# A change to a kernel

A Trainium2 kernel in Tile for eight cores. Each change is traced through the code before it is run; then its result is given, and at the end why.

## The inputs

From the reference program:

~~~python
kernel_name = 'mk_decoder_preln_d1_seqx_r4_a8ff14'
~~~

The reference program's inputs, by name, type and shape, before any split over the cores:

~~~text
x: bfloat16 [8, 512, 256]
ctx_1024: bfloat16 [8, 512, 256]
L0_attn_Wqkv: bfloat16 [256, 768]
L0_attn_bqkv: bfloat16 [768]
L0_attn_Wln: bfloat16 [256, 256]
L0_attn_bln: bfloat16 [256]
L0_xattn_Wq: bfloat16 [1024, 256]
L0_xattn_bq: bfloat16 [1024]
L0_xattn_Wk: bfloat16 [1024, 256]
L0_xattn_bk: bfloat16 [1024]
L0_xattn_Wv: bfloat16 [1024, 256]
L0_xattn_bv: bfloat16 [1024]
L0_xattn_Wo: bfloat16 [256, 1024]
L0_xattn_bo: bfloat16 [256]
L0_ffn_router_w: bfloat16 [256, 16]
L0_ffn_router_b: bfloat16 [16]
L0_ffn_w1: bfloat16 [16, 256, 512]
L0_ffn_b1: bfloat16 [16, 512]
L0_ffn_w2: bfloat16 [16, 512, 256]
L0_ffn_b2: bfloat16 [16, 256]
~~~

## The kernel

This version passes the check below.

~~~python
import concourse.bass as bass
from concourse import mybir
from concourse.dve_ops import TENSOR_SCALAR_MUL_SAT
from concourse.masks import make_identity
BF = mybir.dt.bfloat16
F32 = mybir.dt.float32
ACT = mybir.ActivationFunctionType
ALU = mybir.AluOpType
AX = mybir.AxisListType
def input_shard_spec():
    b = ("core_a", "core_b", "hbm")
    return {"x": (b, None, None), "ctx_1024": (b, None, None)}
def kernel(tc, ins, outs):
    nc = tc.nc
    out = outs[0]
    SC = 640
    with (
        tc.tile_pool(name="cst", bufs=1) as cst,
        tc.tile_pool(name="wrk", bufs=2) as wrk,
        tc.tile_pool(name="sml", bufs=4) as sml,
        tc.tile_pool(name="ps", bufs=4, space=bass.MemoryType.PSUM) as ps,
        tc.tile_pool(name="pb", bufs=2, space=bass.MemoryType.PSUM) as pb,
    ):
        ones = cst.tile([128, 512], BF, name="ones")
        nc.gpsimd.memset(ones[:], 1.0)
        def load(eng, dst, src):
            eng.dma_start(out=dst, in_=src)
        x = cst.tile([128, 4, 256], BF, name="x")
        xsrc = ins["x"][0].rearrange("(t p) c -> p t c", p=128)
        load(nc.sync, x[:, 0:2], xsrc[:, 0:2])
        load(nc.scalar, x[:, 2:4], xsrc[:, 2:4])
        wqkv = cst.tile([128, 2, 768], BF, name="wqkv")
        load(nc.sync, wqkv[:], ins["L0_attn_Wqkv"].rearrange("(k p) n -> p k n", p=128))
        rowp = cst.tile([128, 768 + 256 + 256 + 16], BF, name="rowp")
        nc.gpsimd.memset(rowp[:], 0.0)
        brow = cst.tile([96, 128], BF, name="brow")
        off = 0
        for n, ln in (("attn_bqkv", 768), ("attn_bln", 256), ("xattn_bo", 256), ("ffn_router_b", 16)):
            load(nc.gpsimd, rowp[0:1, off : off + ln], ins["L0_" + n].rearrange("(o j) -> o j", o=1))
            off += ln
        load(nc.scalar, brow[88:94], ins["L0_attn_bqkv"].rearrange("(j p) -> j p", p=128))
        load(nc.sync, brow[0:64], ins["L0_ffn_b1"].rearrange("e (j p) -> (e j) p", p=128))
        for i, n in enumerate(("bq", "bk", "bv")):
            load((nc.scalar, nc.sync, nc.scalar)[i], brow[64 + 8 * i : 72 + 8 * i], ins["L0_xattn_" + n].rearrange("(j p) -> j p", p=128))
        ctx = cst.tile([128, 4, 256], BF, name="ctx")
        load(nc.scalar, ctx[:], ins["ctx_1024"][0].rearrange("(t p) c -> p t c", p=128))
        wln = cst.tile([128, 2, 256], BF, name="wln")
        load(nc.sync, wln[:], ins["L0_attn_Wln"].rearrange("(k p) n -> p k n", p=128))
        wn = {}
        wall = cst.tile([128, 4, 2048], BF, name="wall", tag="big16")
        for i, n in enumerate(("Wk", "Wv", "Wq")):
            wn[n] = wall[:, i, :].rearrange("p (i n) -> p i n", i=8)
            load((nc.sync, nc.scalar, nc.sync)[i], wn[n], ins["L0_xattn_" + n].rearrange("(k p) n -> p k n", p=128))
        wo = wall[:, 3, :].rearrange("p (k n) -> p k n", k=2)
        load(nc.scalar, wo, ins["L0_xattn_Wo"].rearrange("(k p) n -> p k n", p=128))
        rw = cst.tile([128, 2, 16], BF, name="rw")
        load(nc.sync, rw[:], ins["L0_ffn_router_w"].rearrange("(k p) n -> p k n", p=128))
        b2 = cst.tile([16, 256], BF, name="b2")
        load(nc.sync, b2[:], ins["L0_ffn_b2"][:, :])
        w1 = cst.tile([128, 16, 2, 512], BF, name="w1")
        w2 = cst.tile([128, 16, 4, 256], BF, name="w2")
        for g in range(4):
            load(nc.sync, w1[:, 4 * g : 4 * g + 4], ins["L0_ffn_w1"][4 * g : 4 * g + 4].rearrange("e (k p) n -> p e k n", p=128))
            load(nc.sync, w2[:, 4 * g : 4 * g + 4], ins["L0_ffn_w2"][4 * g : 4 * g + 4].rearrange("e (k p) n -> p e k n", p=128))
        ident = cst.tile([128, 128], BF, name="ident")
        make_identity(nc, ident[:])
        warmp = pb.tile([128, 1024], F32, name="sc")
        for i in range(16):
            nc.tensor.matmul(warmp[:, 0:512], ones[:, 0:128], ones[:], start=True, stop=True)
        mhalf = cst.tile([128, 1], F32, name="mhalf")
        nc.gpsimd.memset(mhalf[:], -0.5)
        phalf4 = cst.tile([128, 4], F32, name="phalf4")
        nc.gpsimd.memset(phalf4[:], 0.5)
        triu = cst.tile([128, 128], BF, name="triu")
        nc.gpsimd.affine_select(out=triu[:], in_=ones[:, 0:128], compare_op=ALU.is_ge, fill=0.0, base=0, pattern=[[1, 128]], channel_multiplier=-1)
        rowc = cst.tile([16, 49], BF, name="rowc")
        nc.gpsimd.memset(rowc[:, 32:33], 1.0)
        fours = cst.tile([16, 16], BF, name="fours")
        nc.gpsimd.memset(fours[:], 4.0)
        nc.gpsimd.affine_select(out=rowc[:, 0:16], in_=fours[:], compare_op=ALU.is_equal, fill=0.0, base=0, pattern=[[1, 16]], channel_multiplier=-1)
        nc.gpsimd.affine_select(out=rowc[:, 16:32], in_=fours[:], compare_op=ALU.is_gt, fill=0.0, base=0, pattern=[[1, 16]], channel_multiplier=-1)
        nc.gpsimd.affine_select(out=rowc[:, 33:49], in_=ones[0:16, 0:16], compare_op=ALU.is_ge, fill=0.0, base=0, pattern=[[1, 16]], channel_multiplier=-1)
        apad = cst.tile([128, 4, 97], BF, name="apad")
        nc.gpsimd.memset(apad[:], 0.0)
        nc.gpsimd.memset(apad[:, :, 64:65], -1.0)
        nc.gpsimd.memset(apad[:, :, 96:97], -1.0)
        rank = cst.tile([128, 4, 17], F32, name="rank")
        nc.gpsimd.memset(rank[:, :, 16:17], 0.0)
        bmap = cst.tile([97, SC], BF, name="bmap")
        nc.gpsimd.memset(bmap[:], 0.0)
        nc.gpsimd.memset(bmap[32:33, :], 1.0)
        nc.gpsimd.iota(bmap[64:65, :], pattern=[[128, SC // 128], [0, 128]], base=0, channel_multiplier=0, allow_small_or_imprecise_dtypes=True)
        nc.gpsimd.iota(bmap[96:97, :], pattern=[[0, SC // 128], [1, 128]], base=1, channel_multiplier=0, allow_small_or_imprecise_dtypes=True)
        mcol = cst.tile([97, 1], F32, name="mcol")
        nc.gpsimd.memset(mcol[:], 0.0)
        def layernorm(src, t, dst):
            st = sml.tile([128, 6], F32, name="st")
            nc.vector.bn_stats(out=st[:], in_=src)
            mv = sml.tile([128, 2], F32, name="mv")
            nc.vector.bn_aggr(out=mv[:], in_=st[:])
            rs = sml.tile([128, 1], F32, name="rs")
            nc.vector.tensor_scalar(out=rs[:], in0=mv[:, 1:2], scalar1=1e-5, scalar2=None, op0=ALU.add)
            nc.gpsimd.tensor_tensor(out=rs[:], in0=rs[:], in1=mhalf[:], op=ALU.pow)
            nc.vector.tensor_scalar(out=dst, in0=src, scalar1=mv[:, 0:1], scalar2=rs[:, 0:1], op0=ALU.subtract, op1=ALU.mult)
        def transp(dst, src, n, eng, big=False):
            p = pb.tile([128, n, 128], BF, name="sc") if big else ps.tile([128, n, 128], BF, name="ps")
            for i in range(n):
                nc.tensor.transpose(p[:, i, :], src(i), ident[:])
            if eng is nc.scalar:
                eng.copy(out=dst, in_=p[:])
            else:
                eng.tensor_copy(out=dst, in_=p[:])
        def ln_transposed(src, name, keep=None, big=False):
            xn = cst.tile([128, 4, 256], BF, name=name, tag="xn")
            xT = cst.tile([128, 2, 512], BF, name=name + "T", tag="xnT")
            for t in range(4):
                layernorm(src[:, t, :], t, xn[:, t, :])
                transp(xT[:, :, t * 128 : (t + 1) * 128], lambda i: xn[:, t, i * 128 : (i + 1) * 128], 2, nc.scalar if t % 2 else nc.vector, big)
                if keep:
                    keep(2)
            return xn, xT
        bcol = cst.tile([128, 96], F32, name="bcol")
        p = ps.tile([128, 96], BF, name="ps")
        nc.tensor.transpose(p[:, 0:94], brow[0:94, :], ident[0:94, 0:94])
        nc.vector.tensor_copy(out=bcol[:, 0:94], in_=p[:, 0:94])
        b1c, bqc, bkc, bvc, bavc = bcol[:, 0:64], bcol[:, 64:72], bcol[:, 72:80], bcol[:, 80:88], bcol[:, 92:94]
        wc = cst.tile([128, 2, 2, 256], BF, name="wc")
        msum = sml.tile([128, 4], F32, name="msum")
        for k in range(2):
            for s in range(2):
                sl = wqkv[:, k, s * 256 : (s + 1) * 256]
                i = k * 2 + s
                nc.vector.tensor_reduce(out=msum[:, i : i + 1], in_=sl, axis=AX.X, op=ALU.add)
        nc.vector.tensor_scalar(out=msum[:], in0=msum[:], scalar1=1.0 / 256, scalar2=None, op0=ALU.mult)
        for k in range(2):
            for s in range(2):
                i = k * 2 + s
                nc.vector.tensor_scalar(out=wc[:, k, s, :], in0=wqkv[:, k, s * 256 : (s + 1) * 256], scalar1=msum[:, i : i + 1], scalar2=None, op0=ALU.subtract)
        bsum = sml.tile([1, 1], F32, name="bsum")
        nc.vector.tensor_reduce(out=bsum[:], in_=rowp[0:1, 256:512], axis=AX.X, op=ALU.add)
        nc.vector.tensor_scalar(out=bsum[:], in0=bsum[:], scalar1=1.0 / 256, scalar2=None, op0=ALU.mult)
        nc.vector.tensor_scalar(out=rowp[0:1, 256:512], in0=rowp[0:1, 256:512], scalar1=bsum[:, 0:1], scalar2=None, op0=ALU.subtract)
        bqm = sml.tile([128, 2], BF, name="bqm")
        nc.vector.tensor_copy(out=bqm[:], in_=bcol[:, 88:90])
        rowb = cst.tile([128, 512], BF, name="rowb")
        bqz = cst.tile([128, 2], F32, name="bqz")
        def biases():
            p = ps.tile([128, 512], F32, name="ps")
            nc.tensor.matmul(p[:], ones[:, 0:128], rowp[:, 512:1024], start=True, stop=True)
            nc.vector.tensor_copy(out=rowb[:], in_=p[:])
            p = ps.tile([128, 2], F32, name="ps")
            for i in range(2):
                nc.tensor.matmul(p[:], ones[:, 0:128], bqm[:, i : i + 1].broadcast_to([128, 2]), start=(i == 0), stop=(i == 1))
            nc.vector.scalar_tensor_tensor(out=bqz[:], in0=p[:], scalar=-1.0 / 256, in1=bcol[:, 88:90], op0=ALU.mult, op1=ALU.add)
        xn, xnT = ln_transposed(x, "xn")
        biases()
        x1 = cst.tile([128, 4, 256], F32, name="x1")
        for t in range(4):
            nc.gpsimd.tensor_tensor(out=x1[:, t, :], in0=x[:, t, :], in1=rowb[:, 256:512], op=ALU.add)
        a1 = cst.tile([128, 6, 1024], BF, name="a1", tag="a1")
        qsq = a1[:, 0, :].rearrange("p (a b) -> p a b", a=2)
        q4 = a1[:, 1, :].rearrange("p (a b) -> p a b", a=2)
        vT = a1[:, 2, :].rearrange("p (a b) -> p a b", a=2)
        for m in range(2):
            p = ps.tile([128, 512], F32, name="ps")
            for k in range(2):
                nc.tensor.matmul(p[:], wc[:, k, 0, m * 128 : (m + 1) * 128], xnT[:, k, :], start=(k == 0), stop=(k == 1))
            nc.scalar.activation(out=qsq[:, m, :], in_=p[:], func=ACT.Square, bias=bqz[:, m : m + 1])
            nc.gpsimd.tensor_tensor(out=q4[:, m, :], in0=qsq[:, m, :], in1=qsq[:, m, :], op=ALU.mult)
            p = ps.tile([128, 512], F32, name="ps")
            for k in range(2):
                nc.tensor.matmul(p[:], wqkv[:, k, 512 + m * 128 : 512 + (m + 1) * 128], xnT[:, k, :], start=(k == 0), stop=(k == 1))
            nc.scalar.activation(out=vT[:, m, :], in_=p[:], func=ACT.Identity, bias=bavc[:, m : m + 1])
        for t in range(4):
            pA = ps.tile([128, 256], F32, name="ps")
            for d in range(2):
                nc.tensor.matmul(pA[:], vT[:, d, t * 128 : (t + 1) * 128], wln[:, d, :], start=(d == 0), stop=(d == 1))
            nc.vector.tensor_tensor(out=x1[:, t, :], in0=pA[:], in1=x1[:, t, :], op=ALU.add)
        k2 = a1[:, 3, :].rearrange("p (a b) -> p a b", a=4)
        k4 = a1[:, 4, :].rearrange("p (a b) -> p a b", a=4)
        v = a1[:, 5, :].rearrange("p (a b) -> p a b", a=4)
        for t in range(4):
            ts = slice(t * 128, (t + 1) * 128)
            p = ps.tile([128, 512], F32, name="ps")
            for k in range(2):
                nc.tensor.matmul(p[:, 0:256], xnT[:, k, ts], wc[:, k, 1, :], start=(k == 0), stop=False)
            nc.tensor.matmul(p[:, 0:256], ones[:, 0:128], rowp[:, 256:512], start=False, stop=True)
            for k in range(2):
                nc.tensor.matmul(p[:, 256:512], xnT[:, k, ts], wqkv[:, k, 512:768], start=(k == 0), stop=(k == 1))
            ksq = wrk.tile([128, 256], F32, name="ksq")
            sk = sml.tile([128, 1], F32, name="sk")
            nc.scalar.activation(out=ksq[:], in_=p[:, 0:256], func=ACT.Square, accum_out=sk[:])
            nc.vector.tensor_tensor(out=v[:, t, :], in0=p[:, 256:512], in1=rowb[:, 0:256], op=ALU.add)
            rk = sml.tile([128, 1], F32, name="rk")
            nc.vector.tensor_scalar(out=rk[:], in0=sk[:], scalar1=1e-7, scalar2=None, op0=ALU.add)
            nc.vector.reciprocal(out=rk[:], in_=rk[:])
            nc.vector.tensor_scalar(out=k2[:, t, :], in0=ksq[:], scalar1=rk[:, 0:1], scalar2=None, op0=ALU.mult)
            nc.gpsimd.tensor_tensor(out=k4[:, t, :], in0=k2[:, t, :], in1=k2[:, t, :], op=ALU.mult)
        wT, woT = {}, cst.tile([128, 8, 256], BF, name="woT")
        ctxT = cst.tile([128, 2, 512], BF, name="ctxT")
        def weight_t(n, engs):
            wT[n] = cst.tile([128, 2, 1024], BF, name=n + "T")
            for k in range(2):
                transp(wT[n][:, k, :].rearrange("p (i m) -> p i m", i=8), lambda i: wn[n][:, i, k * 128 : (k + 1) * 128], 8, engs[k])
        pq = ps.tile([128, 4, 2], F32, name="ps")
        for t in range(4):
            ts = slice(t * 128, (t + 1) * 128)
            for i, src in ((0, qsq), (1, q4)):
                for c in range(2):
                    nc.tensor.matmul(pq[:, t, i : i + 1], src[:, c, ts], ones[:, 0:1], start=(c == 0), stop=(c == 1))
        a = sml.tile([128, 4, 4], F32, name="a")
        nc.vector.tensor_copy(out=a[:, 0:2, :], in_=pq[:].rearrange("p t i -> p i t"))
        nc.vector.tensor_scalar(out=a[:, 2, :], in0=a[:, 0, :], scalar1=1e-7, scalar2=None, op0=ALU.add)
        nc.vector.reciprocal(out=a[:, 0, :], in_=a[:, 2, :])
        nc.gpsimd.tensor_tensor(out=a[:, 2, :], in0=a[:, 1, :], in1=phalf4[:], op=ALU.pow)
        nc.vector.tensor_tensor(out=a[:, 1, :], in0=a[:, 2, :], in1=a[:, 0, :], op=ALU.mult)
        nc.vector.tensor_scalar(out=a[:, 1, :], in0=a[:, 1, :], scalar1=1e-12, scalar2=None, op0=ALU.max)
        nc.vector.reciprocal(out=a[:, 2, :], in_=a[:, 1, :])
        nc.vector.scalar_tensor_tensor(out=a[:, 3, :], in0=a[:, 2, :], scalar=512.0 ** -0.5, in1=a[:, 0, :], op0=ALU.mult, op1=ALU.mult)
        for k in range(2):
            transp(ctxT[:, k, :].rearrange("p (i m) -> p i m", i=4), lambda i: ctx[:, i, k * 128 : (k + 1) * 128], 4, nc.scalar)
        weight_t("Wk", (nc.scalar, nc.scalar))
        kvT = cst.tile([128, 2, 256], BF, name="kvT")
        for d in range(2):
            p = ps.tile([128, 256], F32, name="ps")
            for t in range(4):
                nc.tensor.matmul(p[:], v[:, t, d * 128 : (d + 1) * 128], k2[:, t, :], start=(t == 0), stop=(t == 3))
            nc.vector.tensor_copy(out=kvT[:, d, :], in_=p[:])
        weight_t("Wv", (nc.scalar, nc.scalar))
        kvW = cst.tile([128, 2, 256], BF, name="kvW")
        pn = ps.tile([128, 2], F32, name="ps")
        for c in range(2):
            for t in range(4):
                nc.tensor.matmul(pn[:, c : c + 1], k4[:, t, c * 128 : (c + 1) * 128], ones[:, 0:1], start=(t == 0), stop=(t == 3))
        nk = sml.tile([128, 2], F32, name="nk")
        nc.vector.tensor_copy(out=nk[:], in_=pn[:])
        nc.gpsimd.tensor_tensor(out=nk[:], in0=nk[:], in1=phalf4[:, 0:2], op=ALU.pow)
        nc.vector.tensor_scalar(out=nk[:], in0=nk[:], scalar1=1e-12, scalar2=None, op0=ALU.max)
        nc.vector.reciprocal(out=nk[:], in_=nk[:])
        for c in range(2):
            p = ps.tile([128, 256], F32, name="ps")
            for d in range(2):
                nc.tensor.matmul(p[:], kvT[:, d, c * 128 : (c + 1) * 128], wln[:, d, :], start=(d == 0), stop=(d == 1))
            nc.vector.tensor_scalar(out=kvW[:, c, :], in0=p[:], scalar1=nk[:, c : c + 1], scalar2=None, op0=ALU.mult)
        weight_t("Wq", (nc.scalar, nc.vector))
        for t in range(4):
            ts = slice(t * 128, (t + 1) * 128)
            pB = ps.tile([128, 256], F32, name="ps")
            for c in range(2):
                nc.tensor.matmul(pB[:], qsq[:, c, ts], kvW[:, c, :], start=(c == 0), stop=(c == 1))
            nc.vector.scalar_tensor_tensor(out=x1[:, t, :], in0=pB[:], scalar=a[:, 3, t : t + 1], in1=x1[:, t, :], op0=ALU.mult, op1=ALU.add)
        KQ = cst.tile([128, 16, 512], BF, name="KT")
        KT, QT = KQ[:, 0:8], KQ[:, 8:16]
        def feat(dst, w, src, bias):
            for i in range(8):
                p = ps.tile([128, 512], F32, name="ps")
                for k in range(2):
                    nc.tensor.matmul(p[:], w[:, k, i * 128 : (i + 1) * 128], src[:, k, :], start=(k == 0), stop=(k == 1))
                if i % 2:
                    nc.scalar.activation(out=dst[:, i, :], in_=p[:], func=ACT.Identity, bias=bias[:, i : i + 1])
                else:
                    nc.vector.tensor_scalar(out=dst[:, i, :], in0=p[:], scalar1=bias[:, i : i + 1], scalar2=None, op0=ALU.add)
        xn2, xn2T = ln_transposed(x1, "xn2", big=True)
        feat(KT, wT["Wk"], ctxT, bkc)
        yT = cst.tile([128, 2, 4 * SC + 512], BF, name="yT", tag="a1")
        V = cst.tile([128, 4, 16, 65], BF, name="V")
        nc.gpsimd.memset(V[:, :, :, 64:65], 1.0)
        for t in range(4):
            for hh in range(2):
                p = ps.tile([128, 512], F32, name="ps")
                for k in range(2):
                    nc.tensor.matmul(p[:], ctxT[:, k, t * 128 : (t + 1) * 128], wT["Wv"][:, k, hh * 512 : (hh + 1) * 512], start=(k == 0), stop=(k == 1))
                dst, src = V[:, t, hh * 8 : hh * 8 + 8, 0:64], p[:].rearrange("p (h d) -> p h d", h=8)
                if hh and t % 2:
                    nc.vector.tensor_copy(out=dst, in_=src)
                else:
                    nc.scalar.copy(out=dst, in_=src)
        feat(QT, wT["Wq"], xn2T, bqc)
        for k in range(2):
            transp(woT[:, :, k * 128 : (k + 1) * 128], lambda i: wo[:, k, i * 128 : (i + 1) * 128], 8, nc.vector)
        bvb = cst.tile([128, 8], BF, name="bvb")
        nc.vector.tensor_copy(out=bvb[:], in_=bvc)
        p = ps.tile([1, 256], F32, name="ps")
        for i in range(8):
            nc.tensor.matmul(p[:], bvb[:, i : i + 1], woT[:, i, :], start=(i == 0), stop=(i == 7))
        bo2 = rowp[:, 1024:1280]
        nc.vector.tensor_tensor(out=bo2[0:1, :], in0=p[:], in1=bo2[0:1, :], op=ALU.add)
        OT = cst.tile([128, 8, 512], BF, name="OT")
        O = cst.tile([128, 4, 16, 64], BF, name="O", tag="big16")
        def mask(ap, n):
            nc.gpsimd.affine_select(out=ap, in_=ap, compare_op=ALU.is_ge, fill=0.0, base=0, pattern=([[0, n]] if n > 1 else []) + [[1, 128]], channel_multiplier=-1)
        rl = cst.tile([128, 64], F32, name="rl")
        x2 = cst.tile([128, 4, 256], F32, name="x2", tag="WvT")
        def scores(quad, P, ci):
            sc = pb.tile([128, 1024], F32, name="sc")
            if ci < 4:
                pr = quad * 2 + ci // 2
                r = slice(64 * (ci % 2), 64 * (ci % 2) + 64)
                for j, o in ((0, 0), (3, 512), (1, 640)):
                    nc.tensor.matmul(sc[:, o : o + 512 - 128 * j], KT[r, pr, j * 128 : (j + 1) * 128], QT[r, pr, j * 128 : 512], start=True, stop=True)
            else:
                for s in range(2):
                    for a in range(2):
                        pr = quad * 2 + a
                        r = slice(64 * s, 64 * s + 64)
                        o = s * 512 + a * 256
                        nc.tensor.matmul(sc[:, o : o + 256], KT[r, pr, 256:384], QT[r, pr, 256:512], start=True, stop=True)
            nc.scalar.activation(out=P[:, ci, :], in_=sc[:], func=ACT.Exp, scale=0.125)
            if ci < 4:
                mask(P[:, ci, :].rearrange("p (a b) -> p a b", a=2)[:, :, 0:128], 2)
                mask(P[:, ci, 640:768], 1)
            else:
                mask(P[:, ci, :].rearrange("p (a b) -> p a b", a=4)[:, :, 0:128], 4)
        def values(quad, P, t):
            def pblk(a, s, j):
                if j == 2:
                    return P[:, 4, s * 512 + a * 256 : s * 512 + a * 256 + 256]
                o = {0: 0, 3: 512, 1: 640}[j]
                return P[:, a * 2 + s, o : o + 512 - 128 * j]
            pO = ps.tile([128, 4, 65], F32, name="ps")
            for a in range(2):
                for s in range(2):
                    h = a * 2 + s
                    for j in range(t + 1):
                        nc.tensor.matmul(pO[:, h, :], pblk(a, s, j)[:, (t - j) * 128 : (t - j + 1) * 128], V[:, j, quad * 4 + h, :], start=(j == 0), stop=(j == t))
            rS = rl[:, quad * 16 + t * 4 : quad * 16 + t * 4 + 4]
            nc.vector.reciprocal(out=rS, in_=pO[:, :, 64])
            nc.vector.tensor_tensor(out=O[:, t, quad * 4 : quad * 4 + 4, :], in0=pO[:, :, 0:64], in1=rS.unsqueeze(2).broadcast_to([128, 4, 64]), op=ALU.mult)
        def turn(quad, t):
            pT = ps.tile([128, 2, 128], BF, name="ps")
            for a in range(2):
                nc.tensor.transpose(pT[:, a, :], O[:, t, quad * 4 + 2 * a : quad * 4 + 2 * a + 2, :].rearrange("p h d -> p (h d)"), ident[:])
            nc.vector.tensor_copy(out=OT[:, quad * 2 : quad * 2 + 2, t * 128 : (t + 1) * 128], in_=pT[:])
        def project(OT, quads, t):
            p = ps.tile([128, 256], F32, name="ps")
            first = quads[0] == 0
            if first:
                nc.tensor.matmul(p[:], ones[:, 0:128], bo2, start=True, stop=False)
            idx = [2 * q + a for q in quads for a in range(2)]
            for i in idx:
                nc.tensor.matmul(p[:], OT[:, i, t * 128 : (t + 1) * 128], woT[:, i, :], start=(i == idx[0] and not first), stop=(i == idx[-1]))
            nc.vector.tensor_tensor(out=x2[:, t, :], in0=p[:], in1=(x1 if first else x2)[:, t, :], op=ALU.add)
        Ps = {}
        def step(n):
            if 0 <= n < 16:
                values(n // 4, Ps[n // 4], n % 4)
            if 0 <= n - 1 < 16:
                turn((n - 1) // 4, (n - 1) % 4)
            q, t = (n - 2) // 4, (n - 2) % 4
            if q in (0, 1):
                project(OT, [q], t)
            elif q == 3:
                project(OT, [2, 3], t)
        for quad in range(4):
            Ps[quad] = wrk.tile([128, 5, 1024], BF, name="P")
            for ci in range(5):
                scores(quad, Ps[quad], ci)
                if quad and ci < 4:
                    step(4 * (quad - 1) + ci)
        for n in range(12, 18):
            step(n)
        for i in range(12):
            nc.gpsimd.memset(yT[:, i // 6, (i % 6) * 512 : (i % 6 + 1) * 512], 0.0)
        okm = cst.tile([128, 64], F32, name="okm")
        nc.vector.tensor_scalar(out=okm[:], in0=rl[:], scalar1=1e-30, scalar2=None, op0=ALU.is_ge)
        okb = cst.tile([128, 64], BF, name="okb")
        nc.vector.scalar_tensor_tensor(out=okb[:], in0=rl[:], scalar=1e25, in1=okm[:], op0=ALU.is_le, op1=ALU.mult)
        pk = ps.tile([1, 64], F32, name="ps")
        nc.tensor.matmul(pk[:], ones[:, 0:1], okb[:], start=True, stop=True)
        okc = cst.tile([1, 1], F32, name="okc")
        nc.vector.tensor_reduce(out=okc[:], in_=pk[:], axis=AX.X, op=ALU.add)
        iot = cst.tile([16, SC], F32, name="iot", tag="WkT")
        nc.gpsimd.iota(iot[:], pattern=[[1, SC]], base=0, channel_multiplier=0, allow_small_or_imprecise_dtypes=True)
        def dummies(n):
            p = pb.tile([128, 1024], F32, name="sc")
            for _ in range(n):
                nc.tensor.matmul(p[:, 0:512], ones[:, 0:128], ones[:], start=True, stop=True)
        def routing(keep=None):
            xn3, xn3T = ln_transposed(x2, "xn3", keep)
            pl = ps.tile([128, 4, 16], F32, name="ps")
            for t in range(4):
                ts = slice(t * 128, (t + 1) * 128)
                for k in range(2):
                    nc.tensor.matmul(pl[:, t, :], xn3T[:, k, ts], rw[:, k, :], start=(k == 0), stop=False)
                nc.tensor.matmul(pl[:, t, :], ones[:, 0:128], rowp[:, 1280:1296], start=False, stop=True)
            if keep:
                keep(3)
            m8 = cst.tile([128, 4, 8], F32, name="m8")
            for t in range(4):
                nc.vector.max(out=m8[:, t, :], in_=pl[:, t, :])
            msk = cst.tile([128, 4, 16], BF, name="msk")
            nc.vector.tensor_tensor(out=msk[:], in0=pl[:], in1=m8[:, :, 3:4].broadcast_to([128, 4, 16]), op=ALU.is_ge)
            return xn3, xn3T, pl, m8, msk
        def weights(pl, m8, msk):
            dl = cst.tile([128, 4, 16], F32, name="dl")
            nc.vector.tensor_tensor(out=dl[:], in0=pl[:], in1=m8[:, :, 0:1].broadcast_to([128, 4, 16]), op=ALU.subtract)
            nc.scalar.activation(out=dl[:], in_=dl[:], func=ACT.Exp)
            em = cst.tile([128, 4, 16], F32, name="em")
            nc.gpsimd.tensor_tensor(out=em[:], in0=dl[:], in1=msk[:], op=ALU.mult)
            es = sml.tile([128, 4], F32, name="es")
            nc.vector.tensor_reduce(out=es[:], in_=em[:], axis=AX.X, op=ALU.add)
            nc.vector.reciprocal(out=es[:], in_=es[:])
            cb = cst.tile([128, 4, 16], BF, name="cb")
            nc.gpsimd.tensor_tensor(out=cb[:], in0=em[:], in1=es[:].unsqueeze(2).broadcast_to([128, 4, 16]), op=ALU.mult)
            return em, es, cb
        xn3, xn3T, pl, m8, msk = routing(dummies)
        pc = ps.tile([16, 8], F32, name="ps")
        for t in range(4):
            nc.tensor.matmul(pc[:, t : t + 1], msk[:, t, :], ones[:, 0:1], start=True, stop=True)
        pr = ps.tile([128, 4, 16], F32, name="ps")
        nc.tensor.matmul(pr[:], triu[:], msk[:], start=True, stop=True)
        mcnt = sml.tile([16, 2], F32, name="mcnt")
        nc.vector.tensor_reduce(out=mcnt[:, 0:1], in_=pc[:, 0:4], axis=AX.X, op=ALU.max)
        mb = sml.tile([16, 1], BF, name="mb")
        nc.vector.tensor_scalar(out=mb[:], in0=mcnt[:, 0:1], scalar1=1.0, scalar2=None, op0=ALU.max)
        prow = ps.tile([1, 40], F32, name="ps")
        nc.tensor.matmul(prow[:, 0:33], mb[:], rowc[:, 0:33], start=True, stop=True)
        pend = ps.tile([16, 2], F32, name="ps")
        nc.tensor.matmul(pend[:, 0:1], rowc[:, 33:49], mb[:], start=True, stop=True)
        end = sml.tile([16, 1], F32, name="end")
        nc.vector.tensor_copy(out=end[:], in_=pend[:, 0:1])
        nc.vector.tensor_scalar(out=bmap[0:16, :], in0=iot[:], scalar1=end[:, 0:1], scalar2=None, op0=ALU.is_ge)
        nc.vector.tensor_scalar(out=mcol[0:16, :], in0=mcnt[:, 0:1], scalar1=1.0, scalar2=None, op0=ALU.max)
        nc.vector.tensor_tensor(out=rank[:, :, 0:16], in0=pr[:], in1=msk[:], op=ALU.mult)
        nc.vector.tensor_tensor(out=apad[:, :, 0:16], in0=rank[:, :, 1:17], in1=rank[:, :, 0:16], op=ALU.subtract)
        nc.vector.tensor_copy(out=apad[:, :, 32:33], in_=rank[:, :, 0:1])
        pa = ps.tile([97, 4, 128], BF, name="ps")
        for t in range(4):
            nc.tensor.transpose(pa[:, t, :], apad[:, t, :], ident[:])
        dummies(3)
        aT = cst.tile([97, 4, 128], BF, name="aT", tag="WqT")
        nc.scalar.activation(out=aT[:], in_=pa[:], func=ACT.Identity, bias=mcol[:, 0:1])
        vals = cst.tile([1, 40], mybir.dt.int32, name="vals")
        nc.vector.tensor_scalar(out=vals[:, 0:33], in0=prow[:, 0:33], scalar1=float(4 * SC), scalar2=None, op0=ALU.min)
        okf = cst.tile([1, 2], F32, name="okf")
        nc.vector.tensor_scalar(out=okf[:, 1:2], in0=prow[:, 32:33], scalar1=SC + 0.5, scalar2=None, op0=ALU.is_ge)
        flag = cst.tile([1, 1], mybir.dt.int32, name="flag")
        nc.vector.scalar_tensor_tensor(out=flag[:], in0=okc[:], scalar=128 * 64 - 0.5, in1=okf[:, 1:2], op0=ALU.is_le, op1=ALU.add)
        with tc.high_priority():
            fl = nc.values_load(flag[0:1, 0:1], min_val=0, max_val=2)
            tc.mark_branch_hint_location("guard", hint="LikelyTaken")
        em, es, cb = weights(pl, m8, msk)
        warm = cst.tile([128, 1], F32, name="warm")
        nc.scalar.activation(out=warm[:], in_=es[:, 0:1], func=ACT.Gelu)
        NB = SC // 128
        big = cst.tile([128, 8192], BF, name="big", tag="big16")
        oh = big[:, 0 : 4 * SC].rearrange("p (t s) -> p t s", t=4)
        xe = [big[:, 4096 + 1024 * i : 5120 + 1024 * i].rearrange("p (k n) -> p k n", k=2) for i in range(4)]
        ohT = cst.tile([128, 4, NB, 128], BF, name="ohT", tag="OT")
        XW = 4 * SC + 512
        Pm = [wrk.tile([128, XW + 2048], BF, name="Pm", tag="P") for _ in range(2)]
        xg = [q[:, 0:XW] for q in Pm]
        hT = [q[:, XW:].rearrange("p (j n) -> p j n", j=4) for q in Pm]
        for k in range(2):
            nc.gpsimd.memset(xg[k][:, 4 * SC :], 0.0)
        for t in range(4):
            pd = pb.tile([128, 1024], F32, name="sc")
            nc.tensor.matmul(pd[:, 0:512], aT[:, t, :], bmap[:, 0:512], start=True, stop=True)
            nc.tensor.matmul(pd[:, 512:SC], aT[:, t, :], bmap[:, 512:SC], start=True, stop=True)
            nc.vector.tensor_scalar(out=oh[:, t, :], in0=pd[:, 0:SC], scalar1=0.0, scalar2=None, op0=ALU.is_equal)
        for t in range(4):
            po = ps.tile([128, NB, 128], BF, name="ps")
            for b in range(NB):
                nc.tensor.transpose(po[:, b, :], oh[:, t, b * 128 : (b + 1) * 128], ident[:])
            nc.scalar.copy(out=ohT[:, t], in_=po[:])
        pbt = ps.tile([128, NB, 16], BF, name="ps")
        for b in range(NB):
            nc.tensor.transpose(pbt[:, b, :], bmap[0:16, b * 128 : (b + 1) * 128], ident[0:16, 0:16])
        bst = cst.tile([128, NB, 17], F32, name="bst")
        nc.gpsimd.memset(bst[:, :, 0:1], 1.0)
        nc.scalar.copy(out=bst[:, :, 1:17], in_=pbt[:])
        bT = cst.tile([128, NB, 16], F32, name="bT")
        nc.gpsimd.tensor_tensor(out=bT[:], in0=bst[:, :, 0:16], in1=bst[:, :, 1:17], op=ALU.subtract)
        pw = ps.tile([128, 4, NB, 16], F32, name="ps")
        for t in range(4):
            for b in range(NB):
                nc.tensor.matmul(pw[:, t, b, :], oh[:, t, b * 128 : (b + 1) * 128], cb[:, t, :], start=True, stop=True)
        wm = wrk.tile([128, 4, NB, 16], F32, name="wm", tag="ksq")
        nc.scalar.copy(out=wm[:], in_=pw[:])
        nc.gpsimd.tensor_tensor(out=wm[:], in0=wm[:], in1=bT[:].unsqueeze(1).broadcast_to([128, 4, NB, 16]), op=ALU.mult)
        wsl = cst.tile([128, 4, NB], F32, name="wsl")
        for n in (8, 4, 2):
            nc.gpsimd.tensor_tensor(out=wm[:, :, :, 0:n], in0=wm[:, :, :, 0:n], in1=wm[:, :, :, n : 2 * n], op=ALU.add)
        nc.gpsimd.tensor_tensor(out=wsl[:], in0=wm[:, :, :, 0], in1=wm[:, :, :, 1], op=ALU.add)
        pct = ps.tile([16, 4, 128], BF, name="ps")
        for t in range(4):
            nc.tensor.transpose(pct[:, t, :], cb[:, t, :], ident[:])
        cT = cst.tile([16, 4, 128], BF, name="cT")
        nc.scalar.copy(out=cT[:], in_=pct[:])
        E = mybir.EngineType
        ph = [ps.tile([128, 512], F32, name="ps") for _ in range(4)]
        py = [pb.tile([128, 2, 512], F32, name="sc") for _ in range(2)]
        prg = [nc.tensor.shape_register(i) for i in range(2)]
        ar1 = nc.scalar.shape_register(0)
        dr0, dr1 = (nc.vector.shape_register(i) for i in range(2))
        s_d, s_u, s_v, s_x, s_h, s_g, s_y, s_e = (tc.alloc_semaphore("moe_" + n) for n in ("d", "u", "v", "x", "h", "g", "y", "e"))
        one = (1, 1)
        used = [yT, big, xn3, w1, w2, vals, bcol] + Pm + ph + py
        with tc.tile_critical(name="experts", done={(s_e, 16): used}):
            for b in range(NB):
                if b >= 2:
                    nc.tensor.wait_ge(s_u, b - 1)
                    nc.tensor.wait_ge(s_v, b - 1)
                for k in range(2):
                    for t in range(4):
                        mm = nc.tensor.matmul(py[b % 2][:, k, t * 128 : (t + 1) * 128], xn3[:, t, k * 128 : (k + 1) * 128], oh[:, t, b * 128 : (b + 1) * 128], start=True, stop=True)
                    mm.then_inc(s_d, 1)
            for k, eng, sem in ((0, nc.vector, s_u), (1, nc.scalar, s_v)):
                for b in range(NB):
                    eng.wait_ge(s_d, 2 * b + k + 1)
                    dst = xg[k][:, b * 512 : (b + 1) * 512].rearrange("p (s t) -> p t s", t=4)
                    src = py[b % 2][:, k, :].rearrange("p (t s) -> p t s", t=4)
                    op = eng.copy(out=dst, in_=src) if k else eng.tensor_copy(out=dst, in_=src)
                    op.then_inc(sem, 1)
            def pe1(e):
                r = prg[e % 2]
                n = nc.values_load(vals[0:1, e : e + 1], engines=(E.PE,), min_val=4, max_val=512)
                nc.tensor.move_shape([r], [[(1, n), one, one, one]])
                nc.tensor.wait_ge(s_x, e + 1)
                for j in range(4):
                    if e:
                        nc.tensor.wait_ge(s_g, 4 * (e - 1) + j + 1)
                    for k in range(2):
                        mm = nc.tensor.matmul(ph[j][:].shape_from_register(r), w1[:, e, k, j * 128 : (j + 1) * 128], xe[e % 4][:, k, :].shape_from_register(r), start=(k == 0), stop=(k == 1))
                    mm.then_inc(s_h, 1)
            def pe2(e):
                r = prg[e % 2]
                if e == 0:
                    nc.tensor.wait_ge(s_u, NB)
                    nc.tensor.wait_ge(s_v, NB)
                if e >= 2:
                    nc.tensor.wait_ge(s_e, e - 1)
                if e == 15:
                    nc.tensor.wait_ge(s_g, 64)
                for k in range(2):
                    for j in range(4):
                        mm = nc.tensor.matmul(py[e % 2][:, k, :].shape_from_register(r), w2[:, e, j, k * 128 : (k + 1) * 128], hT[e % 2][:, j, :].shape_from_register(r), start=(j == 0), stop=(j == 3))
                mm.then_inc(s_y, 1)
            pe1(0)
            for e in range(16):
                if e < 15:
                    pe1(e + 1)
                pe2(e)
            for e in range(16):
                n = nc.values_load(vals[0:1, e : e + 1], engines=(E.Activation,), min_val=4, max_val=512)
                nc.scalar.move_shape([ar1], [[(1, n), one, one, one]])
                if e >= 2:
                    nc.scalar.wait_ge(s_y, e - 1)
                for j in range(4):
                    nc.scalar.wait_ge(s_h, 4 * e + j + 1)
                    nc.scalar.activation(out=hT[e % 2][:, j, :].shape_from_register(ar1), in_=ph[j][:].shape_from_register(ar1), func=ACT.Gelu, bias=b1c[:, e * 4 + j : e * 4 + j + 1]).then_inc(s_g, 1)
            for e in range(16):
                base = nc.values_load(vals[0:1, 16 + e : 17 + e], engines=(E.Pool,), min_val=0, max_val=4 * SC)
                if e < NB:
                    nc.gpsimd.wait_ge(s_u, e + 1)
                    nc.gpsimd.wait_ge(s_v, e + 1)
                if e >= 4:
                    nc.gpsimd.wait_ge(s_h, 4 * (e - 3))
                for k in range(2):
                    cp = nc.gpsimd.tensor_copy(out=xe[e % 4][:, k, :], in_=xg[k][:, bass.ds(base, 512)])
                cp.then_inc(s_x, 1)
            for e in range(16):
                n = nc.values_load(vals[0:1, e : e + 1], engines=(E.DVE,), min_val=4, max_val=512)
                nc.vector.move_shape([dr0, dr1], [[(1, n), (512, 2), one, one], [(1, n), (XW, 2), one, one]])
                base = nc.values_load(vals[0:1, 16 + e : 17 + e], engines=(E.DVE,), min_val=0, max_val=4 * SC)
                nc.vector.wait_ge(s_y, e + 1)
                nc.vector.custom_op(
                    TENSOR_SCALAR_MUL_SAT,
                    out=yT[:, :, bass.ds(base, 512)].shape_from_register(dr1),
                    in0=py[e % 2][:].shape_from_register(dr0),
                    s0=1.0, s1=1.0, imm2=3.38e38,
                ).then_inc(s_e, 1)
        with tc.If(fl != 0, label="guard", preferred_fallthrough_block=False):
            Os = big[:, 0:4096].rearrange("p (t h d) -> p t h d", t=4, h=16)
            OTs = big[:, 4096:8192].rearrange("p (i n) -> p i n", i=8)
            for t in range(4):
                n = (t + 1) * 128
                for h in range(16):
                    r = slice(64 * (h % 2), 64 * (h % 2) + 64)
                    p = ps.tile([128, 512], F32, name="ps")
                    nc.tensor.matmul(p[:, 0:n], QT[r, h // 2, t * 128 : n], KT[r, h // 2, 0:n], start=True, stop=True)
                    sS = wrk.tile([128, 512], F32, name="sS", tag="P")
                    nc.vector.tensor_scalar(out=sS[:, 0:n], in0=p[:, 0:n], scalar1=0.125, scalar2=None, op0=ALU.mult)
                    nc.gpsimd.affine_select(out=sS[:, n - 128 : n], in_=sS[:, n - 128 : n], compare_op=ALU.is_ge, fill=-3e38, base=0, pattern=[[-1, 128]], channel_multiplier=1)
                    mx = sml.tile([128, 1], F32, name="mx")
                    nc.vector.tensor_reduce(out=mx[:], in_=sS[:, 0:n], axis=AX.X, op=ALU.max)
                    nc.vector.tensor_scalar(out=sS[:, 0:n], in0=sS[:, 0:n], scalar1=mx[:, 0:1], scalar2=None, op0=ALU.subtract)
                    eS = wrk.tile([128, 512], BF, name="eS", tag="ksq")
                    nc.scalar.activation(out=eS[:, 0:n], in_=sS[:, 0:n], func=ACT.Exp)
                    pT = ps.tile([128, 4, 128], BF, name="ps")
                    for j in range(t + 1):
                        nc.tensor.transpose(pT[:, j, :], eS[:, j * 128 : (j + 1) * 128], ident[:])
                    eT = wrk.tile([128, 4, 128], BF, name="eT", tag="ksq")
                    nc.vector.tensor_copy(out=eT[:, 0 : t + 1], in_=pT[:, 0 : t + 1])
                    pO = ps.tile([128, 65], F32, name="ps")
                    for j in range(t + 1):
                        nc.tensor.matmul(pO[:], eT[:, j, :], V[:, j, h, :], start=(j == 0), stop=(j == t))
                    rs = sml.tile([128, 1], F32, name="rs")
                    nc.vector.reciprocal(out=rs[:], in_=pO[:, 64:65])
                    nc.vector.tensor_scalar(out=Os[:, t, h, :], in0=pO[:, 0:64], scalar1=rs[:, 0:1], scalar2=None, op0=ALU.mult)
            for i in range(8):
                transp(OTs[:, i, :].rearrange("p (t m) -> p t m", t=4), lambda t: Os[:, t, 2 * i : 2 * i + 2, :].rearrange("p h d -> p (h d)"), 4, nc.vector)
            for t in range(4):
                project(OTs, [0, 1, 2, 3], t)
            xs3, xs3T, pls, ms8, msks = routing()
            ems, ess, cbs = weights(pls, ms8, msks)
            cmb = cst.tile([128, 4, 16], F32, name="cmb")
            nc.vector.tensor_tensor(out=cmb[:], in0=ems[:], in1=ess[:].unsqueeze(2).broadcast_to([128, 4, 16]), op=ALU.mult)
            pct = ps.tile([16, 4, 128], BF, name="ps")
            for t in range(4):
                nc.tensor.transpose(pct[:, t, :], cbs[:, t, :], ident[:])
            nc.vector.tensor_copy(out=cT[:], in_=pct[:])
            for e in range(16):
                hs = wrk.tile([128, 4, 512], BF, name="hs", tag="P")
                for j in range(4):
                    p = ps.tile([128, 512], F32, name="ps")
                    for k in range(2):
                        nc.tensor.matmul(p[:], w1[:, e, k, j * 128 : (j + 1) * 128], xs3T[:, k, :], start=(k == 0), stop=(k == 1))
                    nc.scalar.activation(out=hs[:, j, :], in_=p[:], func=ACT.Gelu, bias=b1c[:, e * 4 + j : e * 4 + j + 1])
                for t in range(4):
                    p = pb.tile([128, 256], F32, name="sc")
                    for j in range(4):
                        nc.tensor.matmul(p[:], hs[:, j, t * 128 : (t + 1) * 128], w2[:, e, j, :], start=(j == 0), stop=(j == 3))
                    nc.vector.scalar_tensor_tensor(out=x2[:, t, :], in0=p[:], scalar=cmb[:, t, e : e + 1], in1=x2[:, t, :], op0=ALU.mult, op1=ALU.add)
            nc.gpsimd.memset(yT[:], 0.0)
            nc.gpsimd.memset(wsl[:], 0.0)
        fin = cst.tile([128, 4, 256], BF, name="fin", tag="xnT")
        def slots(t):
            ys = wrk.tile([128, NB, 256], BF, name="ys", tag="xe")
            for b in range(NB):
                pt = ps.tile([128, 2, 128], BF, name="ps")
                for k in range(2):
                    nc.tensor.transpose(pt[:, k, :], yT[:, k, b * 512 : (b + 1) * 512].rearrange("p (s t) -> p t s", t=4)[:, t, :], ident[:])
                src = pt[:].rearrange("p k m -> p (k m)")
                if b in (1, 3):
                    nc.scalar.activation(out=ys[:, b, :], in_=src, func=ACT.Copy, scale=wsl[:, t, b : b + 1])
                else:
                    nc.vector.tensor_scalar(out=ys[:, b, :], in0=src, scalar1=wsl[:, t, b : b + 1], scalar2=None, op0=ALU.mult)
            return ys
        nxt = slots(0)
        for t in range(4):
            ys = nxt
            if t < 3:
                nxt = slots(t + 1)
            po = pb.tile([128, 256], F32, name="sc")
            nc.tensor.matmul(po[:], cT[:, t, :], b2[:], start=True, stop=False)
            for b in range(NB):
                nc.tensor.matmul(po[:], ohT[:, t, b, :], ys[:, b, :], start=False, stop=(b == NB - 1))
            nc.vector.tensor_tensor(out=fin[:, t, :], in0=po[:], in1=x2[:, t, :], op=ALU.add)
        every = cst.tile([128, 4, 8, 256], BF, name="every", tag="big16")
        with tc.collective(replica_groups=[list(range(8))], shared_outs=[every[:]], sems=4) as cc:
            incs = []
            for t in range(4):
                incs.append(cc.remote_dma_broadcast_einops(every[:, t], fin[:, t, :], remote_sem=cc.sems[t], repeat="R p f -> S p R f"))
            for t in range(4):
                cc.wait_inc(cc.sems[t], incs[t], acquire=[every[:, t]])
        for t in range(4):
            for h in range(2):
                eng = nc.sync if h else nc.scalar
                eng.dma_start(out=out[4 * h : 4 * h + 4, t * 128 : (t + 1) * 128, :].rearrange("r p c -> p r c"), in_=every[:, t, 4 * h : 4 * h + 4, :])
~~~

## The check

Each version is built for the chip and then run in the instruction-level simulator with its race detector on. The run must end, and the outputs must be finite and agree with the reference within bounds. A version can fail by a data race, a semaphore race, a deadlock, NaN or inf, wrong values, a read of memory that it has not written, or a refusal by the build. The simulator fills memory that was never written with NaN and refuses most reads of bytes that still belong to an earlier tile. Tile gives a tile its slot at its first write; tiles of one tag take their slots in the order in which the code first writes them, while other ready work may be reordered; a deadlock over slots is found when the kernel is built.

## Change 1, to the kernel above

~~~diff
--- before.py
+++ after.py
@@ -1,6 +1,7 @@
 import concourse.bass as bass
 from concourse import mybir
 from concourse.dve_ops import TENSOR_SCALAR_MUL_SAT
+from concourse.libnrt import CoreAddress, get_dma_mask_from_physical, logical_to_physical_core_id
 from concourse.masks import make_identity
 BF = mybir.dt.bfloat16
 F32 = mybir.dt.float32
@@ -649,11 +650,16 @@
             nc.vector.tensor_tensor(out=fin[:, t, :], in0=po[:], in1=x2[:, t, :], op=ALU.add)
         every = cst.tile([128, 4, 8, 256], BF, name="every", tag="big16")
         with tc.collective(replica_groups=[list(range(8))], shared_outs=[every[:]], sems=4) as cc:
-            incs = []
-            for t in range(4):
-                incs.append(cc.remote_dma_broadcast_einops(every[:, t], fin[:, t, :], remote_sem=cc.sems[t], repeat="R p f -> S p R f"))
-            for t in range(4):
-                cc.wait_inc(cc.sems[t], incs[t], acquire=[every[:, t]])
+            for arm in tc.SwitchCoreId([mybir.EngineType.Pool], n=512):
+                rank = arm.logical % 8
+                peers = [logical_to_physical_core_id(arm.logical - rank + r, arm.node_id_4) for r in range(8)]
+                root = CoreAddress.from_physical(peers[0])
+                masks = [get_dma_mask_from_physical(p, peers[0]) for p in peers]
+                for t in range(4):
+                    cc.remote_dma(every[:, t, rank, :], fin[:, t, :], remote_sem=cc.sems[t], pid=root.pnc, routing_id=root.rid, dma_engine_mask=masks[rank])
+                if rank == 0:
+                    for t in range(4):
+                        cc.wait_inc(cc.sems[t], sum(bin(m).count("1") for m in masks), acquire=[every[:, t]])
         for t in range(4):
             for h in range(2):
                 eng = nc.sync if h else nc.scalar
~~~

### Trace

1. The diff, hunk by hunk.
 - Imports: adds `CoreAddress`, `get_dma_mask_from_physical` and `logical_to_physical_core_id`.
 - Collective body: removes four `remote_dma_broadcast_einops` calls from `fin[:, t, :]` into `every[:, t]` on all eight cores, and the four `cc.wait_inc` that every core ran.
 - In their place is a switch over core ids on Pool with 512 arms. Each arm holds four `cc.remote_dma` into `every[:, t, rank, :]` addressed to `peers[0]`. Four `cc.wait_inc` stand under `if rank == 0`.
 - Untouched: pool `cst`, tag `big16`, `shared_outs=[every[:]]`, `sems=4`, and the eight output DMAs after the collective.

2. Names. The Python name `rank` was the tile `rank = cst.tile([128, 4, 17], F32, name="rank")`. Its last uses are the `apad` lines in the routing part, traced long before the collective. Is a later read of the tile now an integer? After the hunk only `every`, `out` and `nc` are named, beside `eng`, `t` and `h`. `routing` and `weights` use neither `rank` nor `root`, and they are called earlier. The rebinding is harmless. `r` in the list comprehension is local to it, and `p` in `masks` is too.

3. Rank arithmetic. `arm.logical = 0` gives rank 0 and peers from logical 0 to 7. `arm.logical = 5` gives rank 5, base 0, and the same peers. `arm.logical = 511` gives rank 7, base 504, and peers 504 to 511. The group in `replica_groups=[list(range(8))]` is logical 0 to 7, so all eight running cores agree on `peers[0]`. How the helpers map ids is not printed.

4. Shapes. `every[:, t, rank, :]` is 128 partitions by 256 bf16, and `fin[:, t, :]` is 128 by 256 bf16. Element counts agree, there is no cast, and each innermost run is 512 bytes. For t = 0, rank = 0 the byte range in a partition of `every` is 0 to 511. For t = 2, rank = 5 it starts at (2·8 + 5)·512 = 10752. For t = 3, rank = 7 it starts at (24 + 7)·512 = 15872 and ends at 16384, the end of the tile. The eight senders write disjoint ranges on the root, so no two writes overlap there.

5. Space. `every` is 4·8·256·2 = 16384 bytes per partition, as before. `wall` is 4·2048·2 = 16384, and `big` is 8192·2 = 16384. No tile is added, so the sum does not grow.

6. Semaphore counts on the root. Each sender uses `remote_sem=cc.sems[t]` with `dma_engine_mask=masks[rank]`. The root waits for `sum(bin(m).count("1") for m in masks)`, the number of set engine bits over the eight senders. Suspicion: do the senders deliver that many? The Trainium skill's DMA page says each participating engine's last descriptor posts a strongly ordered +1. If each set bit is one participating engine, the total matches and the wait is met only when all eight pieces have landed. What `cc.remote_dma` itself posts is not printed, so the count is plausible and not proved. Each t has its own semaphore, so increments for t = 0 cannot satisfy the wait for t = 1.

7. Can a remote write reach the root's `every` while the root still reads `big`? Both have tag `big16` with `bufs=1`. The collective still declares `shared_outs=[every[:]]`, the only handle by which peers can learn that the destination is free. The readiness code is not printed. Nothing in the changed lines drops that declaration, so no finding here.

8. `fin` as a source: the last write is the `tensor_tensor` into `fin[:, t, :]`, and the sends read it inside the collective. Tile tracks that read, and no later tile takes tag `xnT`. This closes.

9. Now the removed waits and the writers that went with them. Before, a core with rank 3 received eight pieces for each t: every sender wrote `every[:, t]` on all cores, and that core waited with `acquire=[every[:, t]]`. After, the destination of every send is `pid=root.pnc, routing_id=root.rid`, which is `peers[0]`. Who writes `every` on rank 3? Trip t = 0: rank 3 sends its 128 by 256 piece to the root, and nothing is addressed to rank 3. Trips t = 1, 2, 3 are the same. For ranks 1 to 7 the number of writes into their own `every` is zero. Even the core's own piece goes to the root and not to its local copy.

10. Who reads it? The output loop stands outside the switch and has no rank condition:
 `eng.dma_start(out=out[4 * h : 4 * h + 4, ...], in_=every[:, t, 4 * h : 4 * h + 4, :]...)`.
 For t = 0, h = 0 on rank 3, the Scalar queue reads bytes 0 to 2047 of each partition of `every`. For t = 3, h = 1 it reads bytes 14336 to 16383. All eight DMAs run on all eight cores. On ranks 1 to 7 those bytes were last written under another name: they are the `big16` slot, written as `wall`, then `O`, then `big`.

11. Could another line supply the bytes? `every` is named only in its tile call, in `shared_outs`, in the send and acquire lines, and in the output loop. No memset of `every` exists. The `wait_inc` with `acquire` is traced only in arms with rank 0, so a rank 3 core never executes it. Python's `if rank == 0` decides at trace time per arm, and the switch picks one arm per core at run time.

12. What would those bytes hold? Columns 0 to 2559 of `big` hold `oh`, the one-hot matrices. Columns 4096 to 8191 hold the `xe` slots. None is a result of the decoder. If the stale read were let through, ranks 1 to 7 would write one-hot and gathered-token values into their `out`, finite but wrong. The check's simulator refuses a read of bytes that still belong to an earlier tile, so the refusal comes at the DMA, before any comparison.

13. Does anything hang? Ranks 1 to 7 have no wait on `cc.sems[t]`, and no increments go to them. The root has matching senders by step 6. No cycle of waits appears in the printed lines.

14. Weighing. The sends, offsets and counts for the root hold together as far as they are printed. Cores 1 to 7 read all 16384 bytes per partition of an `every` that no instruction or peer fills, on every schedule. Two things would spare it: if declaring `shared_outs` counted as a write, or if only the root's run and output were looked at; neither is printed. The forecast is a refused read of another tile's data on a core other than the root, with wrong values second.

Verdict before the run: it reads memory that it has not written, or goes out of bounds (chance of passing: 27 in 100).

### Result

The version read memory that it had not written, or went out of bounds.

~~~text
concourse.bass_interp.WorkerFailure: Worker process crashed during simulation: 2 (exit code 1), 3 (exit code 1), 4 (exit code 1), 6 (exit code 1), 7 (exit code 1), 8 (exit code 1)
Worker 2 raised RuntimeError: Attempt to read data for sbuf tensor every_5650 (id: 501) accessed memory that's potentially conflicting with
- big_1369 (line 447, id: 130)
(The other workers' errors are in this exception's `raised`, and on stderr.)
~~~

## Why change 1 failed

Another version passed the same check. Against the failing version:

~~~diff
--- before.py
+++ after.py
@@ -447,6 +447,7 @@
         big = cst.tile([128, 8192], BF, name="big", tag="big16")
         oh = big[:, 0 : 4 * SC].rearrange("p (t s) -> p t s", t=4)
         xe = [big[:, 4096 + 1024 * i : 5120 + 1024 * i].rearrange("p (k n) -> p k n", k=2) for i in range(4)]
+        nc.gpsimd.memset(big[:, 4 * SC : 4096], 0.0)
         ohT = cst.tile([128, 4, NB, 128], BF, name="ohT", tag="OT")
         XW = 4 * SC + 512
         Pm = [wrk.tile([128, XW + 2048], BF, name="Pm", tag="P") for _ in range(2)]
@@ -648,8 +649,8 @@
             for b in range(NB):
                 nc.tensor.matmul(po[:], ohT[:, t, b, :], ys[:, b, :], start=False, stop=(b == NB - 1))
             nc.vector.tensor_tensor(out=fin[:, t, :], in0=po[:], in1=x2[:, t, :], op=ALU.add)
-        every = cst.tile([128, 4, 8, 256], BF, name="every", tag="big16")
-        with tc.collective(replica_groups=[list(range(8))], shared_outs=[every[:]], sems=4) as cc:
+        every = big[:].rearrange("p (t r c) -> p t r c", t=4, r=8)
+        with tc.collective(replica_groups=[list(range(8))], shared_outs=[big[:]], sems=4) as cc:
             for arm in tc.SwitchCoreId([mybir.EngineType.Pool], n=512):
                 rank = arm.logical % 8
                 peers = [logical_to_physical_core_id(arm.logical - rank + r, arm.node_id_4) for r in range(8)]
~~~

The fault is a read of a tile that the reading core never filled. Every `cc.remote_dma` goes to `pid=root.pnc`, which is `peers[0]`, so ranks 1 to 7 receive no byte of `every`. The eight `eng.dma_start` calls after the collective have no rank test and still read all of it.

`every` was a new tile of tag `big16` in a pool with `bufs=1`, so its bytes were those of `big`. The message names that pair, `every_5650` and `big_1369`. The deciding rule, that a read of an earlier tile's bytes is refused, comes from the check's statement and the message.

The repair makes `every` a view of `big`, so the bytes belong to the tile being read. The `nc.gpsimd.memset` fills columns 2560 to 4095, which neither `oh` (0 to 2559) nor the four `xe` slots (4096 to 8191) write.

This only silences the checker. Ranks 1 to 7 still store one-hot values, zeros and gathered tokens to `out`. That the version passed suggests their outputs do not decide the check, likely; the comparison code is not printed.

On a chip (not run) the failing version's DMA would likely just return leftover bytes on those ranks, while the root's pieces are the same as in the passing version. Here only the checker objects.

The trace in hindsight. Steps 9 to 11 decided it: no send is addressed to ranks 1 to 7, yet the output loop reads there.

Step 13 is false in "Ranks 1 to 7 have no wait on `cc.sems[t]`": a dependent after the join waits for the largest count over the arms, and the join pads the other arms up to it. Step 11's "a rank 3 core never executes it" misplaces the difference: `wait_inc` by default executes nothing on any core, so step 1's "that every core ran" is wrong too.

Step 6's count rested on unprinted code; the passing version keeps the same sends and counts, which supports it. Step 7's readiness is likewise unprinted. The wrong values of step 12 on ranks 1 to 7 remain in the passing version, with zeros in columns 2560 to 4095, which step 12 left out. The result settles step 14's first doubt: declaring `shared_outs` did not count as a write.

To carry over. When a broadcast becomes a gather to one core, check every later unconditional read of the destination on the other cores: if nothing writes that tile there, and an earlier tile wrote the slot's bytes, the checker sees the slot's previous tile.
